# A change to a kernel

A Trainium2 kernel in raw Bass. Each change is traced through the code before it is run; then its result is given, and at the end why.

## The inputs

From the reference program:

~~~python
kernel_name = 'mk_cond_seq_d2_seqx_r4_c5be8f'
~~~

The reference program's inputs, by name, type and shape:

~~~text
x: float32 [64, 64, 256]
cond_256: float32 [64, 64]
L0_cond_norm_w: float32 [256, 64]
L0_cond_up_w: float32 [2048, 256]
L0_cond_down_w: float32 [256, 1024]
L1_cond_Wd: float32 [128, 256]
L1_cond_bd: float32 [128]
L1_cond_Wu: float32 [256, 128]
L1_cond_bu: float32 [256]
L1_cond_Wdd: float32 [32768, 64]
L1_cond_bdd: float32 [32768]
L1_cond_Wdu: float32 [32768, 64]
L1_cond_bdu: float32 [32768]
~~~

## The kernel

This version passes the check below. Parts that the changes do not touch are left out, as marked.

~~~python
from contextlib import ExitStack
import concourse.bass as bass
from concourse import mybir
from concourse.alu_op_type import AluOpType as ALU
ACT = mybir.ActivationFunctionType
AX = mybir.AxisListType
F32 = mybir.dt.float32
F32R = mybir.dt.float32r
BF16 = mybir.dt.bfloat16
P = 128
BATCH, SEQ, D, C = 64, 64, 256, 64
FF, BN = 1024, 128
TILES = BATCH * SEQ // P
K = D // P
PER = P // SEQ
FC = FF // P
# ... lines 17 to 51 stand in the diff
        xt_in = sb("xt_in", [P, 2, K, P])
        h_all = sb("h_all", [P, K, P])
        h_hi = sb("h_hi", [P, 2, K, P], F32R)
        h_lo = sb("h_lo", [P, 2, K, P], F32R)
        gelu = sb("gelu", [P, 2, HALF])
        hid = sb("hid", [P, FF])
# ... lines 58 to 64 stand in the diff
        numbers = sb("numbers", [P, 3])
        weight_sum = sb("weight_sum", [P, 4])
        ident_b = sb("ident_b", [P, P], BF16)
# ... lines 68 to 79 stand in the diff
        down_relu = sb("down_relu", [P, 2, P])
        x1_bias = sb("x1_bias", [P, 2, D])
# ... lines 82 to 111 stand in the diff
        squared, rms_steps = sem("squared"), sem("rms_steps")
        gelu_done, hid_made, peak_steps = sem("gelu_done"), sem("hid_made"), sem("peak_steps")
# ... lines 114 to 119 stand in the diff
        down_ready, down_copied = sem("down_ready"), sem("down_copied")
        down_turned, relu_done = sem("down_turned"), sem("relu_done")
        up_ready, bias_added, out_made = sem("up_ready"), sem("bias_added"), sem("out_made")
        out_stored = [sem(f"out_stored{p}") for p in range(2)]
        RMS_STEPS, PEAK_STEPS = 7, 4
# ... lines 125 to 256 stand in the diff
                        pool.wait_ge(rms_steps, done + n)
                    pool.tensor_tensor(result, one, other, op).then_inc(rms_steps, 1)
            walk0(pool, root)
            pool.wait_ge(small_in, 64)
# ... lines 261 to 297 stand in the diff
                    if half == 0:
# ... lines 299 to 323 stand in the diff
                    act.copy(x1_t[:, s % 2].rearrange("p k c -> p (k c)"), x1_t_ps[s % 2][:, 0:D]
                             ).then_inc(x1_copied, 1)
                if live(t, 1):
                    act.wait_ge(down_ready, t)
                    after(act, down_turned, t - 2)
                    act.copy(down_sb[:, (s + 1) % 2, :], down_ps[(s + 1) % 2][:, 0:P]).then_inc(down_copied, 1)
                if live(t, 2):
                    act.wait_ge(down_turned, t - 1)
# ... lines 332 to 342 stand in the diff
                                  scale_t[:, :, bass.ds(t * PER, PER)].unsqueeze(3).to_broadcast([P, K, PER, SEQ]),
                                  ALU.mult).then_inc(h_scaled, 1)
                dve.wait_ge(h_scaled, t + 1)
                after(dve, val_ready, 2 * (t - 1))
# ... lines 347 to 352 stand in the diff
                after(dve, quant_made, t)
                dve.tensor_tensor(hid[:, half * HALF:(half + 1) * HALF], gelu[:, half, :], val_ps[half][:],
                                  ALU.mult).then_inc(hid_made, 1)
            def quantise(t, p):
                top, clipped, inverse, scale = (peak[:, p, n:n + 1] for n in range(4))
                r, done = rms[:, p, 4:5], t * PEAK_STEPS
                dve.wait_ge(hid_made, t * 2 + 2)
                dve.tensor_reduce(top, hid[:], AX.X, ALU.max, apply_absolute_value=True).then_inc(peak_steps, 1)
                dve.wait_ge(rms_steps, (t + 1) * RMS_STEPS)
                dve.wait_ge(peak_steps, done + 1)
                dve.tensor_scalar(clipped, top, r, TINY, ALU.mult, ALU.max).then_inc(peak_steps, 1)
                dve.wait_ge(peak_steps, done + 2)
                dve.reciprocal(inverse, clipped).then_inc(peak_steps, 1)
                dve.wait_ge(peak_steps, done + 3)
                dve.tensor_scalar(scale, inverse, r, QMAX, ALU.mult, ALU.mult).then_inc(peak_steps, 1)
                dve.wait_ge(peak_steps, done + 4)
                dve.tensor_scalar(hid[:], hid[:], scale, ROUND, ALU.mult, ALU.add).then_inc(hid_rounded, 1)
                dve.wait_ge(hid_rounded, t + 1)
                after(dve, quant_turned, t)
                dve.tensor_scalar(quant[:], hid[:], ROUND, QMAX, ALU.subtract, ALU.min).then_inc(quant_made, 1)
            def residual(t, p):
                dve.wait_ge(y_ready, t + 1)
                dve.tensor_scalar(factor[:, p:p + 1], peak[:, p, 1:2], weight_sum[:, 2:3], 1.0 / QMAX,
                                  ALU.mult, ALU.mult).then_inc(factor_made, 1)
                dve.wait_ge(factor_made, t + 1)
                tile = x1[:, bass.ds(t, 1), :].rearrange("p t d -> p (t d)")
                dve.scalar_tensor_tensor(out=tile, in0=y_ps, scalar=factor[:, p:p + 1], in1=tile,
                                         op0=ALU.mult, op1=ALU.add).then_inc(x1_made, 1)
            def quantise_weights():
                w = down_raw[:].rearrange("p c d -> p (c d)")
                dve.wait_ge(weights_total, 1)
                dve.tensor_scalar(weight_sum[:, 2:3], bank_y[:, 0:1], 1.0 / (D * FF), TINY, ALU.mult, ALU.max
                                  ).then_inc(weight_steps, 1)
                dve.wait_ge(weight_steps, 1)
                dve.reciprocal(weight_sum[:, 3:4], weight_sum[:, 2:3]).then_inc(weight_steps, 1)
                dve.wait_ge(weight_steps, 2)
                dve.tensor_scalar(w, w, weight_sum[:, 3:4], ROUND, ALU.mult, ALU.add).then_inc(weight_steps, 1)
                dve.wait_ge(weight_steps, 3)
                dve.tensor_scalar(w, w, ROUND, 1.0, ALU.subtract, ALU.min).then_inc(weight_steps, 1)
# ... lines 392 to 431 stand in the diff
                if live(t, 3):
# ... lines 433 to 460 stand in the diff
                        pe.matmul(bank[:], hi, up_lo[:, k, cols], start=False, stop=False)
                        last = pe.matmul(bank[:], hi, up_hi[:, k, cols], start=False, stop=(k == K - 1))
# ... lines 463 to 476 stand in the diff
            pe.wait_ge(norm_in, 16)
            for k in range(K):
# ... lines 479 to 521 stand in the diff
                    for b in range(PER):
                        rows = slice(b * SEQ, (b + 1) * SEQ)
                        for k in range(K):
                            last = pe.matmul(down_ps[q][rows, 0:BN], x1_t[:, q, k, rows], w1[:, w, b, k, 0, :],
                                             start=(k == 0), stop=(k == K - 1))
                    last.then_inc(down_ready, 1)
                if live(t, 2):
                    q = s % 2
                    pe.wait_ge(down_copied, t - 1)
# ... lines 531 to 537 stand in the diff
                        rows = slice(b * SEQ, (b + 1) * SEQ)
# ... lines 539 to 545 stand in the diff
    up_rows = lambda a, *rest: a.reshape(K, P, BN, *rest)
    down_gen = wdd.reshape(BN, K, n_chunk, ROWS, C).transpose(2, 1, 4, 3, 0)
    up_gen = wdu.reshape(K, P, n_chunk, ROWS, C).transpose(2, 0, 4, 3, 1)
    both = lambda a, b: np.stack([down_rows(a).transpose(2, 1, 0), up_rows(b).transpose(2, 0, 1)], axis=2)
    return {
        "x": x.reshape(TILES, P, D),
        "x_t": x.reshape(TILES, P, K, P).transpose(0, 3, 2, 1),
        "cond_t": cond.T,
        "norm_t": norm_w.T,
        "up_t": up_w.reshape(2 * FF, K, P).transpose(2, 1, 0),
        "down_t": down_w.reshape(D, FC, P).transpose(2, 1, 0),
        "gen_w": np.concatenate([down_gen, up_gen]).reshape(CHUNKS, P, ROWS * P),
        "base_w": both(wd, wu),
        "base_b": both(bdd, bdu),
        "down_bias": bd.reshape(BN, 1),
        "up_bias": bu.reshape(1, D),
    }
def kernel(x, cond_256, L0_cond_norm_w, L0_cond_up_w, L0_cond_down_w, L1_cond_Wd, L1_cond_bd, L1_cond_Wu,
# ... lines 564 to 572 left out
    args = {name: nc.dram_tensor(f"in_{name}", a.shape, mybir.dt.from_np(a.dtype), kind="ExternalInput").ap()
            for name, a in arrays.items()}
    out = nc.dram_tensor("out", [TILES, P, D], F32, kind="ExternalOutput").ap()
    build(nc, **args, out=out)
    r = run_bass_kernel_spmd(nc, [{f"in_{name}": a for name, a in arrays.items()}], core_ids=[0])
    return r.results[0]["out"].reshape(BATCH, SEQ, D)
~~~

## The check

Each version is built for the chip and then run in the instruction-level simulator with its race detector on. The run must end, and the outputs must be finite and agree with the reference within bounds. A version can fail by a data race, a semaphore race, a deadlock, NaN or inf, wrong values, a read of memory that it has not written, or a refusal by the build. The simulator fills memory that was never written with NaN and refuses most reads of bytes that still belong to an earlier tile.

## Change 1, to the kernel above

~~~diff
--- before.py
+++ after.py
@@ -17,35 +17,30 @@
 HALF = FF // 2
 ROWS = 4
 CHUNKS = 2 * BN // ROWS
-EARLY = 16
-SLOTS = 3
+SLOTS = 4
+MAKERS = CHUNKS // SLOTS
 PAIRS = TILES // 2
-RING = 4
+RING = 8
+WRING = 4
 ROUND = 12582912.0
 QMAX = 127.0
 DELTA = 0.1
 EPS = 1e-6
 TINY = 1e-5
-assert EARLY + SLOTS * PAIRS == CHUNKS
-def slot_of(q):
-    return (q + SLOTS - EARLY % SLOTS) % SLOTS
-def use_of(q):
-    return sum(slot_of(x) == slot_of(q) for x in range(q))
+assert MAKERS % 2 == 0 and PAIRS - MAKERS // 2 == RING
 def after(engine, semaphore, value):
     if not isinstance(value, int) or value > 0:
         engine.wait_ge(semaphore, value)
 def build(nc, x, x_t, cond_t, norm_t, up_t, down_t, gen_w, base_w, base_b, down_bias, up_bias, out):
-    scratch = nc.dram_tensor("layer1_weights", [BATCH, K, 2, P, P], F32, kind="Internal").ap()
+    scratch = nc.dram_tensor("layer1_weights", [BATCH, K, 2 * P, P], F32, kind="Internal").ap()
     with ExitStack() as ctx:
         def sb(name, shape, dt=F32):
             return ctx.enter_context(nc.sbuf_tensor(name, shape, dt))
         def sem(name):
             return ctx.enter_context(nc.semaphore(name))
         x1 = sb("x1", [P, TILES, D])
-        up_raw = sb("up_raw", [P, K, 2 * FF])
         up_hi = sb("up_hi", [P, K, 2 * FF], F32R)
         up_lo = sb("up_lo", [P, K, 2 * FF], F32R)
-        down_raw = sb("down_raw", [P, FC, D])
         down_q = sb("down_q", [P, FC, D], BF16)
         norm_sb = sb("norm_sb", [C, D])
         scale_t = sb("scale_t", [P, K, BATCH])
@@ -58,7 +53,7 @@
         quant = sb("quant", [P, FF], BF16)
         quant_t = sb("quant_t", [P, FC, P], BF16)
         square = sb("square", [P, D])
-        sumsq = sb("sumsq", [P, 2])
+        meansq = sb("meansq", [P, 2])
         rms = sb("rms", [P, 2, 5])
         peak = sb("peak", [P, 2, 4])
         factor = sb("factor", [P, 2])
@@ -68,12 +63,15 @@
         ident = sb("ident", [P, P])
         ones = sb("ones", [P, P])
         cond2 = sb("cond2", [P, P])
+        cond2_hi = sb("cond2_hi", [P, P], F32R)
+        cond2_lo = sb("cond2_lo", [P, P], F32R)
         chunk_in = sb("chunk_in", [P, SLOTS, ROWS * P])
+        chunk_hi = sb("chunk_hi", [P, SLOTS, ROWS * P], F32R)
+        chunk_lo = sb("chunk_lo", [P, SLOTS, ROWS * P], F32R)
         chunk_out = sb("chunk_out", [P, SLOTS, ROWS * P])
         base = sb("base", [P, K, 2, P])
         base_raw = sb("base_raw", [P, 2, K, 2, P])
-        delta_in = sb("delta_in", [P, RING, PER, K, 2, P])
-        w1 = sb("w1", [P, RING, PER, K, 2, P])
+        w1 = sb("w1", [P, WRING, PER, K, 2, P])
         x1_tile = sb("x1_tile", [P, RING, D])
         x1_t = sb("x1_t", [P, 2, K, P])
         down_sb = sb("down_sb", [P, 2, P])
@@ -82,30 +80,37 @@
         out_sb = sb("out_sb", [P, 2, D])
         down_bias_sb = sb("down_bias_sb", [P, 1])
         up_bias_sb = sb("up_bias_sb", [P, D])
+        with ExitStack() as start:
+            up_raw = start.enter_context(nc.sbuf_tensor("up_raw", [P, K, 2 * FF], F32))
+            down_raw = start.enter_context(nc.sbuf_tensor("down_raw", [P, FC, D], F32))
+            down_size = start.enter_context(nc.sbuf_tensor("down_size", [P, FC, D], BF16))
+        delta_in = sb("delta_in", [P, RING, PER, K, 2, P])
         banks = [ctx.enter_context(nc.psum_tensor(f"bank{i}", [P, HALF], F32)) for i in range(4)]
         bank_t = ctx.enter_context(nc.psum_tensor("bank_t", [P, FC, P], BF16))
         bank_y = ctx.enter_context(nc.psum_tensor("bank_y", [P, HALF], F32))
         bank_g = [ctx.enter_context(nc.psum_tensor(f"bank_g{i}", [P, HALF], F32)) for i in range(2)]
         gate_ps, val_ps = [banks[0], banks[2]], [banks[1], banks[3]]
         y_ps = bank_y[:, 0:D]
-        chunk_ps = [bank_g[0], bank_g[1], bank_g[0]]
         x1_t_ps = [banks[0], banks[1]]
         down_ps = [banks[2], banks[3]]
         turned_ps = [bank_y, bank_y]
         up_ps = [bank_g[0], bank_g[1]]
         cond_in, norm_in, down_in = sem("cond_in"), sem("norm_in"), sem("down_in")
         up_in = [sem(f"up_in{n}") for n in range(4)]
-        x_first, x_rest, small_in = sem("x_first"), sem("x_rest"), sem("small_in")
+        small_in = sem("small_in")
+        x_here = [sem(f"x_here{p}") for p in range(2)]
         xt_here = [sem(f"xt_here{p}") for p in range(2)]
         cleared, identity_made, ones_made = sem("cleared"), sem("identity_made"), sem("ones_made")
         identf_made, numbers_made = sem("identf_made"), sem("numbers_made")
         scale_ready, scale_made = sem("scale_ready"), sem("scale_made")
+        cond_hi_made, cond_split = sem("cond_hi_made"), sem("cond_split")
         up_hi_made, up_lo_made = sem("up_hi_made"), sem("up_lo_made")
         weights_summed, weights_total = sem("weights_summed"), sem("weights_total")
         weight_steps, down_q_made = sem("weight_steps"), sem("down_q_made")
         base_steps = sem("base_steps")
         chunk_here = [sem(f"chunk_here{s}") for s in range(SLOTS)]
         chunk_stored = [sem(f"chunk_stored{s}") for s in range(SLOTS)]
+        chunk_hi_made, chunk_split = sem("chunk_hi_made"), sem("chunk_split")
         chunk_made, chunk_copied = sem("chunk_made"), sem("chunk_copied")
         h_scaled, h_hi_made, h_split = sem("h_scaled"), sem("h_hi_made"), sem("h_split")
         gate_ready, val_ready = sem("gate_ready"), sem("val_ready")
@@ -114,6 +119,7 @@
         hid_rounded, quant_made = sem("hid_rounded"), sem("quant_made")
         quant_turned, quant_copied = sem("quant_turned"), sem("quant_copied")
         y_ready, factor_made, x1_made = sem("y_ready"), sem("factor_made"), sem("x1_made")
+        delta_first = sem("delta_first")
         delta_here = [sem(f"delta_here{s}") for s in range(RING)]
         x1_here = [sem(f"x1_here{s}") for s in range(RING)]
         w1_made, x1_turned, x1_copied = sem("w1_made"), sem("x1_turned"), sem("x1_copied")
@@ -125,132 +131,144 @@
         PIECES = [(FF + 0, FF + HALF), (0, HALF), (FF + HALF, 2 * FF), (HALF, FF)]
         block = ctx.enter_context(nc.Block())
         def walk0(engine, step):
-            for p in range(2):
-                step(p, 0, p, first=(p == 0), last=False)
-            with engine.Fori(1, PAIRS - 1) as pair:
+            def pair_of_tiles(pair, makes):
                 for p in range(2):
-                    step(pair * 2 + p, pair, p, first=False, last=False)
-            for p in range(2):
-                step(TILES - 2 + p, PAIRS - 1, p, first=False, last=(p == 1))
-        def walk1(engine, step, lag):
-            for t in range(RING):
-                step(t, 0, t % RING)
-            with engine.Fori(1, TILES // RING) as four:
+                    t = pair * 2 + p
+                    splits = makes and not (isinstance(t, int) and t == MAKERS - 1)
+                    step(t, pair, p, makes, splits)
+            pair_of_tiles(0, True)
+            with engine.Fori(1, MAKERS // 2 - 1) as pair:
+                pair_of_tiles(pair, True)
+            pair_of_tiles(MAKERS // 2 - 1, True)
+            with engine.Fori(MAKERS // 2, PAIRS - 1) as pair:
+                pair_of_tiles(pair, False)
+            pair_of_tiles(PAIRS - 1, False)
+        def walk1(engine, step, lag, done=0):
+            for t in range(done, RING):
+                step(t, 0, t)
+            with engine.Fori(1, TILES // RING - 1) as eight:
                 for s in range(RING):
-                    step(four * RING + s, four, s)
-            for t in range(TILES, TILES + lag):
-                step(t, TILES // RING, t % RING)
+                    step(eight * RING + s, eight, s)
+            for t in range(TILES - RING, TILES + lag):
+                step(t, t // RING, t % RING)
         def live(t, back):
             return not isinstance(t, int) or 0 <= t - back < TILES
-        def chunk(pair, c):
-            return EARLY + pair * SLOTS + c
-        def chunk_use(pair, c):
-            return pair + use_of(EARLY + c)
+        def is_tile(t, which):
+            return isinstance(t, int) and t == which
         @block.sync
         def _(sp):
-            def load_chunk(q, s):
-                sp.dma_start(chunk_in[:, s, :], gen_w[q]).then_inc(chunk_here[s], 16)
-            def store_chunk(q, s, m, i):
+            def load_chunk(t, c):
+                sp.dma_start(chunk_in[:, c, :], gen_w[t * SLOTS + c]).then_inc(chunk_here[c], 16)
+            def store_chunk(t, c):
+                q = t * SLOTS + c
                 sp.wait_ge(chunk_copied, q + 1)
-                target = scratch[:, :, m, bass.ds(i * ROWS, ROWS), :].rearrange("b k r c -> k b (r c)")
-                sp.dma_start(target, chunk_out[:, s, :]).then_inc(chunk_stored[s], 16)
-            def load_xt(t, p):
+                target = scratch[:, :, bass.ds(q * ROWS, ROWS), :].rearrange("b k r c -> k b (r c)")
+                sp.dma_start(target, chunk_out[:, c, :]).then_inc(chunk_stored[c], 16)
+            def load_x(t, p):
                 sp.dma_start(xt_in[:, p], x_t[t]).then_inc(xt_here[p], 16)
+                sp.dma_start(x1[:, bass.ds(t, 1), :].rearrange("p t d -> p (t d)"), x[t]).then_inc(x_here[p], 16)
+            def load_up(n):
+                a, b = PIECES[n]
+                sp.dma_start(up_raw[:, :, a:b], up_t[:, :, a:b]).then_inc(up_in[n], 16)
+            load_chunk(0, 0)
+            sp.dma_start(norm_sb[:], norm_t).then_inc(norm_in, 16)
+            load_up(0)
             sp.wait_ge(cleared, 1)
-            sp.dma_start(cond2[0:C, 0:BATCH], cond_t).then_inc(cond_in, 16)
-            sp.dma_start(cond2[C:P, BATCH:P], cond_t).then_inc(cond_in, 16)
-            for q in range(SLOTS):
-                load_chunk(q, slot_of(q))
-            sp.dma_start(norm_sb[:], norm_t).then_inc(norm_in, 16)
-            for p in range(2):
-                load_xt(p, p)
-            for n, (a, b) in enumerate(PIECES):
-                sp.dma_start(up_raw[:, :, a:b], up_t[:, :, a:b]).then_inc(up_in[n], 16)
-                if n == 1:
-                    sp.dma_start(x1[:, 0:2, :], x[0:2].rearrange("t p d -> p t d")).then_inc(x_first, 16)
-            for q in range(EARLY):
-                store_chunk(q, slot_of(q), 0, q)
-                sp.wait_ge(chunk_made, q + 1)
-                load_chunk(q + SLOTS, slot_of(q))
+            for k in range(K):
+                sp.dma_start(cond2[k * C:(k + 1) * C, k * BATCH:(k + 1) * BATCH], cond_t).then_inc(cond_in, 16)
+            load_x(0, 0)
+            load_chunk(0, 1)
+            load_up(1)
+            load_chunk(0, 2)
+            load_chunk(0, 3)
+            load_up(2)
+            load_up(3)
             sp.dma_start(down_raw[:], down_t).then_inc(down_in, 16)
-            sp.dma_start(x1[:, 2:TILES, :], x[2:TILES].rearrange("t p d -> p t d")).then_inc(x_rest, 16)
+            load_x(1, 1)
+            for c in range(SLOTS):
+                sp.wait_ge(chunk_split, c + 1)
+                load_chunk(1, c)
+            def step(t, pair, p, makes, splits):
+                if makes:
+                    for c in range(SLOTS):
+                        store_chunk(t, c)
+                        if splits and not is_tile(t, MAKERS - 2):
+                            sp.wait_ge(chunk_split, (t + 1) * SLOTS + c + 1)
+                            load_chunk(t + 2, c)
+                        if c == 1 and not is_tile(t, TILES - 2) and not is_tile(t, TILES - 1):
+                            sp.wait_ge(h_split, t + 1)
+                            load_x(t + 2, p)
+                else:
+                    if not is_tile(t, TILES - 2) and not is_tile(t, TILES - 1):
+                        sp.wait_ge(h_split, t + 1)
+                        load_x(t + 2, p)
+                    if is_tile(t, MAKERS):
+                        return
+                    if p == 1:
+                        sp.dma_start(delta_in[:, bass.ds(pair - MAKERS // 2, 1)]
+                                     .rearrange("p t b k m c -> p (t b k m) c"),
+                                     delta_of(pair - MAKERS // 2)).then_inc(delta_first, 16)
+            def delta_of(t):
+                return scratch[bass.ds(t * PER, PER)].rearrange("b k (m r) c -> r (b k m) c", m=2)
+            def walk0_sync(step):
+                def pair_of_tiles(pair, makes):
+                    for p in range(2):
+                        t = pair * 2 + p
+                        step(t, pair, p, makes, makes and not is_tile(t, MAKERS - 1))
+                pair_of_tiles(0, True)
+                with sp.Fori(1, MAKERS // 2 - 1) as pair:
+                    pair_of_tiles(pair, True)
+                pair_of_tiles(MAKERS // 2 - 1, True)
+                for c in range(SLOTS):
+                    sp.wait_ge(chunk_stored[c], 16 * MAKERS)
+                with sp.Fori(MAKERS // 2, PAIRS - 1) as pair:
+                    pair_of_tiles(pair, False)
+                pair_of_tiles(PAIRS - 1, False)
+            walk0_sync(step)
             for target, source in ((base_raw[:, 0], base_w), (base_raw[:, 1], base_b),
                                    (down_bias_sb[:], down_bias), (up_bias_sb[:], up_bias.to_broadcast([P, D]))):
                 sp.dma_start(target, source).then_inc(small_in, 16)
-            def chunks0(t, pair, c, m, i, more):
-                q = chunk(pair, c)
-                store_chunk(q, c, m, i)
-                if more:
-                    sp.wait_ge(chunk_made, q + 1)
-                    load_chunk(q + SLOTS, c)
-            def step0(t, pair, p, m, i, more):
-                for c in ((0, 1) if p == 0 else (2,)):
-                    chunks0(t, pair, c, m, i + c, more)
-                if more:
-                    sp.wait_ge(h_split, t + 1)
-                    load_xt(t + 2, p)
-            turn = (CHUNKS // 2 - EARLY) // SLOTS
-            with sp.Fori(0, turn) as pair:
-                for p in range(2):
-                    step0(pair * 2 + p, pair, p, 0, pair * SLOTS + EARLY, True)
-            for p in range(2):
-                for c in ((0, 1) if p == 0 else (2,)):
-                    q = chunk(turn, c)
-                    chunks0(2 * turn + p, turn, c, q // (CHUNKS // 2), q % (CHUNKS // 2), True)
-                sp.wait_ge(h_split, 2 * turn + p + 1)
-                load_xt(2 * turn + p + 2, p)
-            with sp.Fori(turn + 1, PAIRS - 1) as pair:
-                for p in range(2):
-                    step0(pair * 2 + p, pair, p, 1, pair * SLOTS + EARLY - CHUNKS // 2, True)
-            for p in range(2):
-                step0(TILES - 2 + p, PAIRS - 1, p, 1, chunk(PAIRS - 1, 0) - CHUNKS // 2, False)
-            for s in range(SLOTS):
-                sp.wait_ge(chunk_stored[s], 16 * (use_of(EARLY + s) + PAIRS))
-            sp.wait_ge(x1_made, TILES)
-            def load1(t, four, s):
-                sp.dma_start(delta_in[:, s].rearrange("p b k m c -> p (b k m) c"),
-                             scratch[bass.ds(t * PER, PER)].rearrange("b k m r c -> r (b k m) c")
-                             ).then_inc(delta_here[s], 16)
+            def copy_x1(t, s):
+                sp.wait_ge(x1_made, t + 1)
                 sp.dma_start(x1_tile[:, s, :], x1[:, bass.ds(t, 1), :].rearrange("p t d -> p (t d)")
                              ).then_inc(x1_here[s], 16)
-            def store1(t, p, count):
-                sp.wait_ge(out_made, t + 1)
-                sp.dma_start(out[t], out_sb[:, p, :]).then_inc(out_stored[p], 16)
-            for s in range(RING):
-                load1(s, 0, s)
-            with sp.Fori(0, TILES // RING - 1) as four:
-                for s in range(RING):
-                    t = four * RING + s
+            for t in range(RING):
+                copy_x1(t, t)
+            def step1(t, eight, s):
+                if not isinstance(t, int) or t + RING < TILES:
                     sp.wait_ge(w1_made, t + 1)
                     sp.wait_ge(x1_turned, t + 1)
-                    load1(t + RING, four, s)
-                    store1(t, s % 2, 0)
-            for t in range(TILES - RING, TILES):
-                store1(t, t % 2, 0)
+                    sp.dma_start(delta_in[:, s].rearrange("p b k m c -> p (b k m) c"), delta_of(t + RING)
+                                 ).then_inc(delta_here[s], 16)
+                    copy_x1(t + RING, s)
+                if live(t, 3):
+                    sp.wait_ge(out_made, t - 2)
+                    q = (s + 1) % 2
+                    sp.dma_start(out[t - 3], out_sb[:, q, :]).then_inc(out_stored[q], 16)
+            walk1(sp, step1, 3)
             for p in range(2):
                 sp.wait_ge(out_stored[p], 16 * TILES // 2)
         @block.gpsimd
         def _(pool):
             pool.memset(cond2[:], 0.0).then_inc(cleared, 1)
             pool.memset(ident[:], 0.0).then_inc(cleared, 1)
+            minus_half, eps, one_half = (numbers[:, n:n + 1] for n in range(3))
+            for place, value in ((minus_half, -0.5), (eps, EPS), (one_half, 1.5)):
+                pool.memset(place, value).then_inc(numbers_made, 1)
+            pool.memset(ones[:], 1.0).then_inc(ones_made, 1)
             pool.wait_ge(cleared, 2)
             pool.affine_select(out=ident[:], in_=ident[:], compare_op=ALU.not_equal, fill=1.0, base=0,
                                pattern=[[-1, P]], channel_multiplier=1).then_inc(identf_made, 1)
             pool.wait_ge(identf_made, 1)
             pool.tensor_copy(ident_b[:], ident[:]).then_inc(identity_made, 1)
-            pool.memset(ones[:], 1.0).then_inc(ones_made, 1)
-            minus_half, eps, one_half = (numbers[:, n:n + 1] for n in range(3))
-            for place, value in ((minus_half, -0.5), (eps, EPS), (one_half, 1.5)):
-                pool.memset(place, value).then_inc(numbers_made, 1)
             pool.wait_ge(numbers_made, 3)
-            def root(t, pair, p, first, last):
+            def root(t, pair, p, makes, splits):
                 v, guess, sq, fix, r = (rms[:, p, n:n + 1] for n in range(5))
                 done = t * RMS_STEPS
                 pool.wait_ge(squared, t + 1)
-                if not isinstance(t, int) or t >= 2:
-                    pool.wait_ge(peak_steps, (t - 1) * PEAK_STEPS)
+                after(pool, peak_steps, (t - 1) * PEAK_STEPS)
                 for n, (result, one, other, op) in enumerate((
-                        (v, sumsq[:, p:p + 1], eps, ALU.add), (guess, v, minus_half, ALU.pow),
+                        (v, meansq[:, p:p + 1], eps, ALU.add), (guess, v, minus_half, ALU.pow),
                         (sq, guess, guess, ALU.mult), (sq, sq, v, ALU.mult), (fix, sq, minus_half, ALU.mult),
                         (fix, fix, one_half, ALU.add), (r, guess, fix, ALU.mult))):
                     if n:
@@ -261,37 +279,57 @@
             pool.tensor_scalar(base[:], base_raw[:, 1], DELTA, None, ALU.mult).then_inc(base_steps, 1)
             pool.wait_ge(base_steps, 1)
             pool.tensor_tensor(base[:], base[:], base_raw[:, 0], ALU.add).then_inc(base_steps, 1)
-            pool.wait_ge(x1_made, TILES)
-            def biased(t, four, s):
-                if not isinstance(t, int) or t >= 2:
-                    pool.wait_ge(out_made, t - 1)
+            def biased(t, eight, s):
+                pool.wait_ge(x1_made, t + 1)
+                after(pool, out_made, t - 1)
                 pool.tensor_tensor(x1_bias[:, s % 2, :], x1[:, bass.ds(t, 1), :].rearrange("p t d -> p (t d)"),
                                    up_bias_sb[:], ALU.add).then_inc(bias_added, 1)
             walk1(pool, biased, 0)
         @block.scalar
         def _(act):
-            def copy_chunk(q, s, use):
-                act.wait_ge(chunk_made, q + 1)
-                after(act, chunk_stored[s], use * 16)
-                act.copy(chunk_out[:, s, :], chunk_ps[s][:]).then_inc(chunk_copied, 1)
-            def sum_squares(t, p):
-                after(act, rms_steps, (t - 2) * RMS_STEPS + 1 if not isinstance(t, int) or t >= 2 else 0)
+            def high_chunk(t, c):
+                q = t * SLOTS + c
+                act.wait_ge(chunk_here[c], (t + 1) * 16)
+                after(act, chunk_made, q - SLOTS + 1)
+                act.copy(chunk_hi[:, c, :], chunk_in[:, c, :]).then_inc(chunk_hi_made, 1)
+            def copy_chunk(t, c):
+                act.wait_ge(chunk_made, t * SLOTS + c + 1)
+                after(act, chunk_stored[c], t * 16)
+                act.copy(chunk_out[:, c, :], bank_g[c % 2][:]).then_inc(chunk_copied, 1)
+            def mean_squares(t, pair, p):
+                act.wait_ge(x_here[p], (pair + 1) * 16)
+                after(act, rms_steps, (t - 2) * RMS_STEPS + 1)
                 after(act, squared, t)
                 act.activation(square[:], x1[:, bass.ds(t, 1), :].rearrange("p t d -> p (t d)"), ACT.Square,
-                               scale=D ** -0.5, accum_out=sumsq[:, p:p + 1]).then_inc(squared, 1)
-            copied = 0
-            for n, (a, b) in enumerate(PIECES):
-                for _ in range(2):
-                    copy_chunk(copied, slot_of(copied), use_of(copied))
-                    copied += 1
+                               scale=D ** -0.5, accum_out=meansq[:, p:p + 1]).then_inc(squared, 1)
+            def copy_quant(t):
+                act.wait_ge(quant_turned, t + 1)
+                after(act, y_ready, t)
+                for n in range(2):
+                    blocks = slice(n * FC // 2, (n + 1) * FC // 2)
+                    act.copy(quant_t[:, blocks, :], bank_t[:, blocks, :]).then_inc(quant_copied, 1)
+            def high_up(n):
+                a, b = PIECES[n]
                 act.wait_ge(up_in[n], 16)
                 act.copy(up_hi[:, :, a:b], up_raw[:, :, a:b]).then_inc(up_hi_made, 1)
-            while copied < EARLY:
-                copy_chunk(copied, slot_of(copied), use_of(copied))
-                copied += 1
-            act.wait_ge(x_first, 16)
-            sum_squares(0, 0)
-            def step(t, pair, p, first, last):
+            act.wait_ge(cond_in, 32)
+            act.copy(cond2_hi[:], cond2[:]).then_inc(cond_hi_made, 1)
+            high_chunk(0, 0)
+            high_up(0)
+            high_chunk(0, 1)
+            high_up(1)
+            high_chunk(0, 2)
+            high_chunk(0, 3)
+            mean_squares(0, 0, 0)
+            def step(t, pair, p, makes, splits):
+                if is_tile(t, 0):
+                    for c in range(SLOTS):
+                        copy_chunk(t, c)
+                        if c == 1:
+                            high_up(2)
+                    high_up(3)
+                    for c in range(SLOTS):
+                        high_chunk(t + 1, c)
                 r = rms[:, p, 4:5]
                 for half in range(2):
                     act.wait_ge(gate_ready, t * 2 + half + 1)
@@ -299,25 +337,27 @@
                         act.wait_ge(rms_steps, (t + 1) * RMS_STEPS)
                     after(act, hid_made, t * 2 + half - 1)
                     act.activation(gelu[:, half, :], gate_ps[half][:], ACT.Gelu, scale=r).then_inc(gelu_done, 1)
-                    if half == 0:
-                        c = 0 if p == 0 else 2
-                        copy_chunk(chunk(pair, c), c, chunk_use(pair, c))
-                if not last:
-                    if isinstance(t, int) and t == 1:
-                        act.wait_ge(x_rest, 16)
-                    sum_squares(t + 1, 1 - p)
-                if not first:
+                    if half == 0 and makes and not is_tile(t, 0):
+                        for c in range(2):
+                            copy_chunk(t, c)
+                        if splits:
+                            for c in range(2):
+                                high_chunk(t + 1, c)
+                if is_tile(t, 0):
+                    act.wait_ge(down_in, 16)
+                    act.activation(down_size[:], down_raw[:], ACT.Abs, accum_out=weight_sum[:, 0:1]
+                                   ).then_inc(weights_summed, 1)
+                if not is_tile(t, TILES - 1):
+                    mean_squares(t + 1, pair + p, 1 - p)
+                if not is_tile(t, 0):
                     copy_quant(t - 1)
-                if p == 0:
-                    copy_chunk(chunk(pair, 1), 1, chunk_use(pair, 1))
-            def copy_quant(t):
-                act.wait_ge(quant_turned, t + 1)
-                after(act, y_ready, t)
-                act.copy(quant_t[:], bank_t[:]).then_inc(quant_copied, 1)
-            walk0(act, step)
-            copy_quant(TILES - 1)
-            act.wait_ge(small_in, 64)
-            def step1(t, four, s):
+                    if makes:
+                        for c in range(2, SLOTS):
+                            copy_chunk(t, c)
+                        if splits:
+                            for c in range(2, SLOTS):
+                                high_chunk(t + 1, c)
+            def step1(t, eight, s):
                 if live(t, 0):
                     act.wait_ge(x1_turned, t + 1)
                     after(act, down_ready, t - 1)
@@ -332,11 +372,15 @@
                     after(act, up_ready, t - 3)
                     act.activation(down_relu[:, s % 2, :], turned_ps[s % 2][:, 0:P], ACT.Relu,
                                    bias=down_bias_sb[:]).then_inc(relu_done, 1)
-            walk1(act, step1, 2)
+            walk0(act, step)
+            act.wait_ge(small_in, 64)
+            step1(0, 0, 0)
+            copy_quant(TILES - 1)
+            walk1(act, step1, 2, done=1)
         @block.vector
         def _(dve):
-            def split(t, p):
-                after(dve, xt_here[p], ((t - p) // 2 + 1) * 16 if isinstance(t, int) else 0)
+            def split(t, pair, p):
+                dve.wait_ge(xt_here[p], (pair + 1) * 16)
                 after(dve, h_split, t)
                 dve.tensor_tensor(h_all[:].rearrange("p k (b l) -> p k b l", b=PER),
                                   xt_in[:, p].rearrange("p k (b l) -> p k b l", b=PER),
@@ -347,6 +391,16 @@
                 dve.tensor_copy(h_hi[:, p], h_all[:]).then_inc(h_hi_made, 1)
                 dve.wait_ge(h_hi_made, t + 1)
                 dve.tensor_tensor(h_lo[:, p], h_all[:], h_hi[:, p].bitcast(F32), ALU.subtract).then_inc(h_split, 1)
+            def split_chunk(t, c):
+                q = t * SLOTS + c
+                dve.wait_ge(chunk_hi_made, q + 1)
+                dve.tensor_tensor(chunk_lo[:, c, :], chunk_in[:, c, :], chunk_hi[:, c, :].bitcast(F32),
+                                  ALU.subtract).then_inc(chunk_split, 1)
+            def split_up(n):
+                a, b = PIECES[n]
+                dve.wait_ge(up_hi_made, n + 1)
+                dve.tensor_tensor(up_lo[:, :, a:b], up_raw[:, :, a:b], up_hi[:, :, a:b].bitcast(F32), ALU.subtract
+                                  ).then_inc(up_lo_made, 1)
             def gate(t, half):
                 dve.wait_ge(gelu_done, t * 2 + half + 1)
                 dve.wait_ge(val_ready, t * 2 + half + 1)
@@ -392,40 +446,49 @@
                 dve.wait_ge(weight_steps, 4)
                 dve.tensor_scalar(down_q[:].rearrange("p c d -> p (c d)"), w, -1.0, None, ALU.max
                                   ).then_inc(down_q_made, 1)
+            dve.wait_ge(cond_hi_made, 1)
+            dve.tensor_tensor(cond2_lo[:], cond2[:], cond2_hi[:].bitcast(F32), ALU.subtract).then_inc(cond_split, 1)
+            split_chunk(0, 0)
             dve.wait_ge(scale_ready, 1)
             dve.tensor_scalar(scale_t[:].rearrange("p k b -> p (k b)"), bank_y[:, 0:K * BATCH], 1.0, None, ALU.add
                               ).then_inc(scale_made, 1)
             dve.wait_ge(scale_made, 1)
-            split(0, 0)
-            for n, (a, b) in enumerate(PIECES):
-                dve.wait_ge(up_hi_made, n + 1)
-                dve.tensor_tensor(up_lo[:, :, a:b], up_raw[:, :, a:b], up_hi[:, :, a:b].bitcast(F32), ALU.subtract
-                                  ).then_inc(up_lo_made, 1)
-            def step(t, pair, p, first, last):
+            split(0, 0, 0)
+            split_up(0)
+            split_chunk(0, 1)
+            split_up(1)
+            split_chunk(0, 2)
+            split_chunk(0, 3)
+            split_up(2)
+            split_up(3)
+            def step(t, pair, p, makes, splits):
+                if is_tile(t, 0):
+                    split_chunk(t + 1, 0)
+                    split_chunk(t + 1, 1)
                 gate(t, 0)
-                if isinstance(t, int) and t == 1:
+                if not is_tile(t, TILES - 1):
+                    split(t + 1, pair + p, 1 - p)
+                gate(t, 1)
+                if splits and not is_tile(t, 0):
+                    split_chunk(t + 1, 0)
+                    split_chunk(t + 1, 1)
+                quantise(t, p)
+                if is_tile(t, 0):
                     quantise_weights()
-                if not last:
-                    if not isinstance(t, int):
-                        dve.wait_ge(xt_here[1 - p], (pair + 1 + p) * 16)
-                    split(t + 1, 1 - p)
-                gate(t, 1)
-                quantise(t, p)
-                if not first:
+                else:
                     residual(t - 1, 1 - p)
-                else:
-                    dve.wait_ge(down_in, 16)
-                    dve.tensor_reduce(weight_sum[:, 0:1], down_raw[:].rearrange("p c d -> p (c d)"), AX.X, ALU.add,
-                                      apply_absolute_value=True).then_inc(weights_summed, 1)
-            walk0(dve, step)
-            residual(TILES - 1, 1)
-            dve.wait_ge(base_steps, 2)
-            def step1(t, four, s):
+                if splits:
+                    split_chunk(t + 1, 2)
+                    split_chunk(t + 1, 3)
+            def step1(t, eight, s):
                 if live(t, 0):
-                    dve.wait_ge(delta_here[s], (four + 1) * 16)
-                    after(dve, up_ready, t - 3)
+                    if isinstance(t, int) and t < RING:
+                        dve.wait_ge(delta_first, 16 * RING)
+                    else:
+                        dve.wait_ge(delta_here[s], eight * 16)
+                    after(dve, up_ready, t - WRING + 1)
                     dve.scalar_tensor_tensor(
-                        out=w1[:, s].rearrange("p b k m c -> p b (k m c)"),
+                        out=w1[:, s % WRING].rearrange("p b k m c -> p b (k m c)"),
                         in0=delta_in[:, s].rearrange("p b k m c -> p b (k m c)"), scalar=DELTA,
                         in1=base[:].rearrange("p k m c -> p (k m c)").unsqueeze(1).to_broadcast([P, PER, K * 2 * P]),
                         op0=ALU.mult, op1=ALU.add).then_inc(w1_made, 1)
@@ -433,28 +496,34 @@
                     q = (s + 1) % 2
                     dve.wait_ge(up_ready, t - 2)
                     dve.wait_ge(bias_added, t - 2)
-                    if isinstance(t, int):
-                        after(dve, out_stored[q], (t - 3) // 2 * 16)
-                    else:
-                        dve.wait_ge(out_stored[q], (four * 2 + (s - 3) // 2) * 16)
+                    after(dve, out_stored[q], (eight * (RING // 2) + (s - 3) // 2) * 16)
                     dve.tensor_tensor(out_sb[:, q, :], up_ps[q][:, 0:D], x1_bias[:, q, :], ALU.add
                                       ).then_inc(out_made, 1)
-            walk1(dve, step1, 3)
+            walk0(dve, step)
+            dve.wait_ge(base_steps, 2)
+            for t in range(2):
+                step1(t, 0, t)
+            residual(TILES - 1, 1)
+            walk1(dve, step1, 3, done=2)
         @block.tensor
         def _(pe):
-            def make_chunk(q, s, use):
-                pe.wait_ge(chunk_here[s], (use + 1) * 16)
-                after(pe, chunk_copied, q - (0, 2, 1)[s])
-                pe.matmul(chunk_ps[s][:], cond2[:], chunk_in[:, s, :], start=True, stop=True).then_inc(chunk_made, 1)
+            def make_chunk(t, c):
+                q = t * SLOTS + c
+                pe.wait_ge(chunk_split, q + 1)
+                after(pe, chunk_copied, q - 1)
+                product = bank_g[c % 2][:]
+                pe.matmul(product, cond2_lo[:], chunk_hi[:, c, :], start=True, stop=False)
+                pe.matmul(product, cond2_hi[:], chunk_lo[:, c, :], start=False, stop=False)
+                pe.matmul(product, cond2_hi[:], chunk_hi[:, c, :], start=False, stop=True).then_inc(chunk_made, 1)
             def up_project(t, p, half):
                 pe.wait_ge(h_split, t + 1)
-                for n, (bank, base_col, ready, used) in enumerate((
+                for n, (bank, first_col, ready, used) in enumerate((
                         (gate_ps[half], FF + half * HALF, gate_ready, gelu_done),
                         (val_ps[half], half * HALF, val_ready, hid_made))):
-                    if isinstance(t, int) and t == 0:
+                    if is_tile(t, 0):
                         pe.wait_ge(up_lo_made, 2 * half + n + 1)
                     after(pe, used, t * 2 + half - 1)
-                    cols = slice(base_col, base_col + HALF)
+                    cols = slice(first_col, first_col + HALF)
                     for k in range(K):
                         hi, lo = h_hi[:, p, k, :], h_lo[:, p, k, :]
                         pe.matmul(bank[:], lo, up_hi[:, k, cols], start=(k == 0), stop=False)
@@ -463,14 +532,15 @@
                     last.then_inc(ready, 1)
             def turn_quant(t):
                 pe.wait_ge(quant_made, t + 1)
-                after(pe, quant_copied, t)
+                after(pe, quant_copied, t * 2)
                 for c in range(FC):
                     last = pe.transpose(bank_t[:, c, :], quant[:, c * P:(c + 1) * P], ident_b[:])
                 last.then_inc(quant_turned, 1)
             def down_project(t):
-                pe.wait_ge(quant_copied, t + 1)
                 after(pe, x1_made, t)
                 for c in range(FC):
+                    if c % (FC // 2) == 0:
+                        pe.wait_ge(quant_copied, t * 2 + 1 + c // (FC // 2))
                     last = pe.matmul(y_ps, quant_t[:, c, :], down_q[:, c, :], start=(c == 0), stop=(c == FC - 1))
                 last.then_inc(y_ready, 1)
             pe.wait_ge(cond_in, 32)
@@ -479,43 +549,40 @@
                 last = pe.matmul(bank_y[:, k * BATCH:(k + 1) * BATCH], norm_sb[:, k * P:(k + 1) * P],
                                  cond2[0:C, 0:BATCH], start=True, stop=True)
             last.then_inc(scale_ready, 1)
-            for q in range(EARLY):
-                make_chunk(q, slot_of(q), use_of(q))
-            def step(t, pair, p, first, last):
+            pe.wait_ge(cond_split, 1)
+            for c in range(SLOTS):
+                make_chunk(0, c)
+            def step(t, pair, p, makes, splits):
                 up_project(t, p, 0)
-                c = 0 if p == 0 else 2
-                make_chunk(chunk(pair, c), c, chunk_use(pair, c))
-                if isinstance(t, int) and t == 1:
+                if makes and not is_tile(t, 0):
+                    make_chunk(t, 0)
+                    make_chunk(t, 1)
+                up_project(t, p, 1)
+                if is_tile(t, 0):
                     pe.wait_ge(weights_summed, 1)
                     pe.wait_ge(scale_made, 1)
                     pe.wait_ge(ones_made, 1)
                     pe.matmul(bank_y[:, 0:1], ones[:], weight_sum[:, 0:1], start=True, stop=True
                               ).then_inc(weights_total, 1)
                     pe.wait_ge(identity_made, 1)
-                up_project(t, p, 1)
-                if not first:
-                    turn_quant(t - 1)
-                if p == 0:
-                    make_chunk(chunk(pair, 1), 1, chunk_use(pair, 1))
-                if not first:
-                    if isinstance(t, int) and t == 1:
-                        pe.wait_ge(down_q_made, 1)
-                    down_project(t - 1)
-            walk0(pe, step)
-            turn_quant(TILES - 1)
-            down_project(TILES - 1)
-            pe.wait_ge(x1_made, TILES)
-            pe.wait_ge(identf_made, 1)
-            def step1(t, four, s):
+                    return
+                turn_quant(t - 1)
+                if makes:
+                    make_chunk(t, 2)
+                    make_chunk(t, 3)
+                if is_tile(t, 1):
+                    pe.wait_ge(down_q_made, 1)
+                down_project(t - 1)
+            def step1(t, eight, s):
                 if live(t, 0):
-                    pe.wait_ge(x1_here[s], (four + 1) * 16)
+                    pe.wait_ge(x1_here[s], (eight + 1) * 16)
                     after(pe, x1_copied, t - 1)
                     for k in range(K):
                         last = pe.transpose(x1_t_ps[s % 2][:, k * P:(k + 1) * P],
                                             x1_tile[:, s, k * P:(k + 1) * P], ident[:])
                     last.then_inc(x1_turned, 1)
                 if live(t, 1):
-                    q, w = (s + 1) % 2, (s + RING - 1) % RING
+                    q, w = (s + 1) % 2, (s + WRING - 1) % WRING
                     pe.wait_ge(x1_copied, t)
                     pe.wait_ge(w1_made, t)
                     after(pe, down_copied, t - 2)
@@ -531,7 +598,7 @@
                     after(pe, relu_done, t - 2)
                     pe.transpose(turned_ps[q][:, 0:P], down_sb[:, q, :], ident[:]).then_inc(down_turned, 1)
                 if live(t, 3):
-                    q, w = (s + 1) % 2, (s + RING - 3) % RING
+                    q, w = (s + 1) % 2, (s + WRING - 3) % WRING
                     pe.wait_ge(relu_done, t - 2)
                     after(pe, out_made, t - 4)
                     for b in range(PER):
@@ -539,7 +606,15 @@
                         last = pe.matmul(up_ps[q][rows, 0:D].rearrange("p (k c) -> p k c", k=K),
                                          down_relu[:, q, rows], w1[:, w, b, :, 1, :], start=True, stop=True)
                     last.then_inc(up_ready, 1)
-            walk1(pe, step1, 3)
+            walk0(pe, step)
+            pe.wait_ge(hid_made, 2 * TILES)
+            pe.wait_ge(identf_made, 1)
+            step1(0, 0, 0)
+            turn_quant(TILES - 1)
+            step1(1, 0, 1)
+            down_project(TILES - 1)
+            pe.wait_ge(x1_made, TILES)
+            walk1(pe, step1, 3, done=2)
 def layouts(np, x, cond, norm_w, up_w, down_w, wd, bd, wu, bu, wdd, bdd, wdu, bdu):
     n_chunk = CHUNKS // 2
     down_rows = lambda a, *rest: a.reshape(BN, K, P, *rest)
~~~

### Trace

1. The hunks, in the diff's order.
   - Constants: SLOTS 4, MAKERS 16, RING 8, WRING 4; `scratch` is now [64, 2, 256, 128].
   - SBUF: `up_raw`, `down_raw` and the new `down_size` sit in an inner stack closed before `delta_in`. `meansq`, `cond2_hi/lo` and `chunk_hi/lo` are new; `w1` has 4 slots, `x1_tile` 8.
   - Semaphores: `x_here[2]`, `cond_hi_made`, `cond_split`, `chunk_hi_made`, `chunk_split`, `delta_first`. `x_first` and `x_rest` are gone.
   - Walks: walk0 is split at tile 16 by `makes`; walk1 goes in eights.
   - Sync: chunk loads and stores, `load_x` per tile, first eight delta loads early, stores three steps late.
   - Pool: order of memsets, per-tile `x1_made` wait.
   - Scalar: high parts, abs sum of `down_raw`, `copy_quant` in halves.
   - Vector: chunk split, two early `step1` calls.
   - Tensor: three F32R matmuls per chunk into `bank_g[c % 2]`, and an overlapped tail.

2. Constants. TILES = 32, PAIRS = 16, CHUNKS = 64, so MAKERS = 16 and `PAIRS - MAKERS // 2 == RING` is 8 == 8. walk0 visits pair 0, pairs 1–6, pair 7, pairs 8–14, pair 15: all 32 tiles. Chunk q fills rows 4q to 4q+3 of 256; q = 32 starts at row 128, which is m = 1 in `(m r)`. The layout agrees.

3. Space. The closed stack holds 16384 + 8192 + 4096 = 28672 bytes, and `delta_in` is 32768. The whole, with `delta_in` counted at full size, is close to 200,000 bytes per partition against about 212,992 usable. It fits by more than 12 KB.

4. Do the early delta loads overwrite `up_raw` or `down_raw` in use? The first goes out at t = 17, after `sp.wait_ge(h_split, t + 1)` with value 18. By then the Vector queue has passed `residual(0)`, which waits `y_ready`; that follows `down_q_made`, the last use of `down_raw`. `up_lo_made` 4 was waited on by PE at tile 0, and its `gate_ready`/`val_ready` feed the gates. `down_size` ends with `weights_summed`. All are ordered before the load. The scratch bytes are covered by `chunk_stored[c]` at 16 * 16 = 256 on all four slots.

5. New operands. `cond2_hi` is an ACT copy and `cond2_lo` a Vector subtraction, both F32R, as `up_hi/up_lo` are. A product is [128, 512] fp32, one 2 KiB bank. The first of three has start=True. The untouched quarters of `cond2` are zero from the memset, ordered by `cleared`, then `cond_in` 32. The abs activation accumulates into fp32 `weight_sum`.

6. Chunk ring. `high_chunk(t, c)` waits `chunk_made` ≥ q - 3, so the slot's previous chunk q - 4 is consumed. `split_chunk` follows it. `load_chunk(t + 2, c)` waits `chunk_split` ≥ 4(t + 1) + c + 1, the last reader of the slot's older contents. `make_chunk` waits `chunk_copied` ≥ q - 1, which frees bank c % 2. One store at most is in flight on each slot's `chunk_stored[c]`, since `copy_chunk` waits `chunk_stored[c]` ≥ 16t.

7. Does tile 0 close into a cycle? ACT's `high_up(2)` stands behind `copy_chunk(0, 1)`; PE's chunks need `chunk_split` 1–4, all produced by Vector before `split_up(2)`. `split_chunk(1, 0)` needs `chunk_here[0]` 32, loaded after `chunk_split` 1. PE's `weights_total` waits only ACT's sum. Tile 1: PE's `make_chunk(1, 2)` needs `chunk_split` 7 from the end of Vector step 0. It advances. At the end of the makers, t = 13 loads tile 15's chunks and t = 14 loads none.

8. Tail. PE waits `hid_made` 64 before reusing banks 0–3, then `step1(0)` needs `x1_here[0]` 16 from `copy_x1(0)`. ACT does `step1(0)` before `copy_quant(31)`; Vector makes two w1 tiles before `residual(31)`; PE's `step1(1)` needs `x1_copied` 1 and `w1_made` 1, both available. No cycle. For t = 8, `delta_here[0]` ≥ 16; for t = 24, ≥ 48: the loads for 8, 16 and 24. At t = 32, `out_stored[1]` ≥ 14 * 16, and tile 29 has 14 odd predecessors. w1 reuse at t waits `up_ready` t - 3, tile t - 4.

9. `copy_quant` counts: two per tile; `turn_quant` waits 2t, `down_project` 2t + 1 and 2t + 2. `delta_first` shares eight loads, but its only wait is the full 128, so no partial mix can pass it.

10. `x_here[p]`. Each `load_x` sends two DMAs: `x_t[t]` on `xt_here[p]` and `x[t]` on `x_here[p]`. The next pair for that p goes out after `sp.wait_ge(h_split, t + 1)`. That proves `xt_here`, since `split` waits it. Does it prove `x_here`? That is waited only by `act.wait_ge(x_here[p], (pair + 1) * 16)` in `mean_squares`.

11. While chunks are made, `load_x(t + 2, p)` also stands after `store_chunk(t, 1)`, which waits `chunk_copied` ≥ 4t + 2. ACT makes that copy in step t, after `mean_squares(t)`. The old x load is therefore waited on before the next one is issued. At t = 16, the `chunk_stored` waits include `copy_chunk(15, 3)`, which ACT issues after `mean_squares(16)`. That trip also closes.

12. t = 17, no chunks. sp waits `h_split` ≥ 18 and issues `load_x(19, 1)`. The eighteenth split, `split(17)`, runs in Vector step 16 right after `gate(16, 0)`, which needs `gelu(16, 0)` and `val_ready` for half 0. ACT reaches `mean_squares(17)` only after `gelu(16, 1)`. So nothing says that ACT has passed `x_here[1]` ≥ 144, and nothing else on sp waits for tile 17's x load, issued at t = 15.

13. The two x loads for tiles 17 and 19 can thus both be outstanding on `x_here[1]`. Tile 17 carries it from 128 to 144, tile 19 from 144 to 160. The wait for 144 can be met by some of each. The Trainium skill's DMA page warns of exactly this: two DMAs in flight sharing one semaphore let a wait pass before the earlier one has landed, and completion is not FIFO per issuing engine. That both leave on sp's queue closes nothing. The same holds at t = 18 (tiles 18 and 20, `h_split` 19) and on to t = 29.

14. Could `xt_here` stand in? The x_t load of tile 17 was issued before its x load, and its landing says nothing of the later DMA. The chunk and delta waits concern other transfers. The gap stays open.

15. Weighing. Space, operand legality, the overlay, the chunk pipeline and the tail all close. The one open place is the `x_here` semaphore once the chunk stores no longer hold sp back; a read of stale x1 in `mean_squares(17)` would be its consequence. The race lies in the ordering itself, although timing would usually let tile 17 land first. The forecast is a semaphore race; the doubt is whether the detector counts two DMAs of one queue as ordered.

Verdict before the run: it fails with a semaphore race (chance of passing: 33 in 100).

### Result

The version failed with a semaphore race.

~~~text
SemaphoreRace: SP (I-370) increments semaphore 109:x_here1 from 144 to 160 and is not ordered after Activation (I-3914)'s wait for it >= 144, which can be met by SP (I-323) (incremented it to 144) and also by this update: on hardware the wait may pass after either.
~~~

## Trying a fix

Steps 12 and 13 found this fault: 160 is tile 19's x load from `load_x(t + 2, p)` at t = 17, and 144 is tile 17's. The repair orders each load after Activation's wait; `squared` at t + 1 proves `mean_squares(t)` passed it. Only the branch without chunks lacks this.

~~~diff
--- before.py
+++ after.py
@@ -202,4 +202,5 @@
                     if not is_tile(t, TILES - 2) and not is_tile(t, TILES - 1):
                         sp.wait_ge(h_split, t + 1)
+                        sp.wait_ge(squared, t + 1)
                         load_x(t + 2, p)
                     if is_tile(t, MAKERS):
~~~

`squared` reaches t + 1 only when `mean_squares(t)` completes, after its `x_here[p]` wait, so the load for t + 2 follows that wait. ACT does this in step t - 1 and needs only loads that sp issued earlier, so no cycle forms. Each `squared` increment already follows the previous one through ACT's own wait, so the new wait brings no race. The remaining risk is a fault in the overlay or tail, which the stopped run may have hidden. Chance of passing: 85 in 100.

The patched version passed the check.

The run confirms that the `squared` wait removes the race and that nothing else fails; the patched version was not run on a chip. The patch cures the fault and keeps the change. It also orders more than the race asks: the `x_t` load, and on odd tiles up to t = 29 the `delta_in` load behind it, now wait for `mean_squares(t)` too. Placing the wait between the two DMAs of `load_x` would spare the `x_t` load. At t = 16 it adds no needed order.

## Why change 1 failed

An increment that a wait did not count is safe when ordered after that wait, or after the increments that the wait counted. The message states the lack of this order, and the Trainium skill's DMA page gives the reason. By that page a chip could pass the wait with part of the tile not landed (not run). Before the change, `x_first` and `x_rest` took one DMA each, so no second increment existed.

The trace in hindsight. The forecast was right, by the true cause, and steps 12 and 13 decided it. The doubt about the detector is settled for this case: issue from one queue did not order tile 19's increment after tile 17's.

Step 7 is false in "waits only ACT's sum": that matmul also waits `scale_made` and `ones_made`. Both are made earlier, so no cycle follows, and the patched version ran to its end.

Step 15 is false in "stale x1": `x1` has one slot per tile, and this load is the first write of tile 17's, so the bytes would be unwritten.

To carry over. When several DMAs share a semaphore, check that each increment that a wait does not count is ordered after that wait, or after the increments that the wait counts. A wait on a companion transfer's consumer serves only if it brings one of these orders with it, and a guard that comes only from work ending midway through the loop must be checked in the trips after it.
